# A change to a kernel

A Trainium2 kernel in raw Bass. Each change is traced through the code before it is run; then its result is given, and at the end why.

## The inputs

The reference program's inputs, by name, type and shape:

~~~text
x: float32 [128, 32, 512]
cond_128: float32 [128, 128]
fside_S_0: float32 [32]
L0_cond_weight: float32 [32, 8, 9]
L0_cond_c_weight: float32 [32, 128]
L0_ffn_base_W: float32 [512, 512]
L0_ffn_base_b: float32 [512]
L0_ffn_router_W: float32 [15, 512]
L0_ffn_router_b: float32 [15]
L0_ffn_A: float32 [8, 16, 512]
L0_ffn_B: float32 [8, 512, 16]
L0_ffn_expert_map: int32 [15]
~~~

## The kernel

This version passes the check below. Parts that the changes do not touch are left out, as marked.

~~~python
from contextlib import ExitStack
import concourse.bass as bass
from concourse import mybir
F32 = mybir.dt.float32
BF16 = mybir.dt.bfloat16
F32R = mybir.dt.float32r
I32 = mybir.dt.int32
ALU = mybir.AluOpType
ACT = mybir.ActivationFunctionType
AX_X = mybir.AxisListType.X
P = 128
N, C, L = 128, 32, 512
TAPS, GROUPS, PAD = 9, 4, 4
E, R = 8, 16
ROUTES = 2 * E - 1
TOP = E
LORA_SCALE = 32.0 / 16.0
LOWEST = -3.0e38
CG = C // GROUPS
BP = P // CG
Q = P // CG
TILES = N * C // P
BLK = L // BP
BLKI = BLK + 1
MK = BLK // 2
# ... lines 26 to 32 stand in the diff
FRONT = HR + ROUTES + 1
WIDE = FRONT + L
BANK = 512
HALF = L // 2
XRING = 4
URING = 4
UNROLL = 4
WARM_UP = 6
W_OWN, W_REACH, W_SUM, W_QUARTERS = (1, 2, 4, 7), (0, 3), (9, 10, 5, 8), (11, 6)
W_ALL = 12
COND = N + C + GROUPS + 2 * ROUTES
# ... lines 44 to 46 left out
S_OWN, S_SUM, S_QUARTERS, S_ALL = (0, 1, 5, 8), (2, 3, 6, 9), (4, 7), 10
S_PIECES = ((slice(0, 2), slice(1, 3), (0, 1)), (slice(2, 5), slice(9, 12), (4,)),
            (slice(5, 8), slice(4, 7), (2,)), (slice(8, 10), slice(7, 9), (3,)))
def build(nc, x_first, x_units, x_edges, x_rows, conv_w, wide_w, up_w, base_b, out):
    ctx = ExitStack()
    with ctx:
# ... lines 53 to 61 left out
        conv_hi = sb("conv_hi", [P, S_ALL, P], F32R)
        conv_lo = sb("conv_lo", [P, S_ALL, P], F32R)
        cond_t_sb = cond_in_sb[:, 0:N]
        cond_w_in_sb = cond_in_sb[:, N:N + C].rearrange("p (g o) -> p g o", g=GROUPS)
        conv_b_sb = cond_in_sb[:, N + C:N + C + GROUPS]
        router_b_sb = cond_in_sb[:, N + C + GROUPS:N + C + GROUPS + ROUTES]
        map_sb = cond_in_sb[:, N + C + GROUPS + ROUTES:].bitcast(I32)
        cond_w_sb = sb("cond_w_sb", [P, GROUPS, BP, CG])
        cond_sb = sb("cond_sb", [P, GROUPS, N])
# ... lines 71 to 73 left out
        base_b_sb = sb("base_b_sb", [P, L])
# ... lines 75 to 77 left out
        up_lo = sb("up_lo", [P, L], F32R)
# ... lines 79 to 84 left out
        first_terms = [sb(f"first_terms{i}", [P, 2, Q, MK]) for i in range(START - FIRST)]
        first_edges = sb("first_edges", [P, 2, Q, MK])
        terms = [sb(f"terms{i}", [P, 2, Q, MK]) for i in range(URING)]
        terms_hi = [sb(f"terms_hi{i}", [P, 2, Q, MK], F32R) for i in range(2)]
        terms_lo = [sb(f"terms_lo{i}", [P, 2, Q, MK], F32R) for i in range(2)]
        edges = [sb(f"edges{i}", [P, 2, Q, MK]) for i in range(2)]
        edge_hi = sb("edge_hi", [P, Q, MK], F32R)
        edge_lo = sb("edge_lo", [P, Q, MK], F32R)
# ... lines 93 to 110 left out
        conv_ps = conv_banks[:, :, :].rearrange("p h (j n k) -> p h j n k", j=2, k=MK)
        edge_bank = pb("edge_bank", [P, BANK])
        edge_ps = edge_bank[:, 0:Q * MK].rearrange("p (n k) -> p n k", k=MK)
        odd_bank = pb("odd_bank", [P, BANK])
# ... lines 115 to 117 left out
        cond_ps = edge_bank[:, :].rearrange("p (g n) -> p g n", g=GROUPS)
# ... lines 119 to 121 left out
        wide_in = [sem(f"wide_in{i}") for i in range(RUNS)]
        up_in = sem("up_in")
        base_b_in = sem("base_b_in")
# ... lines 125 to 129 left out
        first_terms_in = [sem(f"first_terms_in{i}") for i in range(START - FIRST)]
        first_edges_in = sem("first_edges_in")
        first_difference = [sem(f"first_difference{i}") for i in range(START - FIRST)]
# ... lines 133 to 138 left out
        up_hi_ready = sem("up_hi_ready")
        up_lo_ready = sem("up_lo_ready")
# ... lines 141 to 146 left out
        xr_loaded = [sem(f"xr_loaded{i}") for i in range(XRING)]
        stored = [sem(f"stored{i}") for i in range(XRING)]
        odd_ready = sem("odd_ready")
        differences_ready = sem("differences_ready")
# ... lines 151 to 154 left out
        edge_lo_ready = sem("edge_lo_ready")
        common_ready = sem("common_ready")
        own_ready = sem("own_ready")
        conv_done = sem("conv_done")
        y_rows_ready = sem("y_rows_ready")
# ... lines 160 to 165 left out
        linear_done = sem("linear_done")
        logits_ready = sem("logits_ready")
        top_ready = sem("top_ready")
# ... lines 169 to 175 left out
        hw_ready = sem("hw_ready")
        hwt_done = sem("hwt_done")
        hw_hi_ready = sem("hw_hi_ready")
        hw_lo_ready = sem("hw_lo_ready")
        out_done = sem("out_done")
        xr_biased = sem("xr_biased")
        out_added = sem("out_added")
# ... lines 183 to 185 left out
        def from_tile(t, least):
            return t >= least
        def up_to_tile(t, most):
            return t <= most
# ... lines 190 to 205 left out
        def _(sync):
            def load_wide(r):
                sync.dma_start(wide_sb[:, r, :], wide_w[:, r, :]).then_inc(wide_in[r], 16)
# ... lines 209 to 224 left out
                    .then_inc(edges_loaded[j], 16)
            for n, rows in enumerate(FIRST_ROWS):
                load_first_x(n, rows)
            load_conv(1)
            load_x(1)
            load_wide(0)
            load_wide(1)
            sync.wait_ge(x_first_in[1], 16)
            load_wide(2)
            load_wide(3)
# ... lines 235 to 251 stand in the diff
            sync.dma_start(xr[1][:, :], x_rows[1]).then_inc(xr_loaded[1], 16)
            load_terms(START + 2, 2)
            load_edges(START // 2 + 1, 1)
# ... lines 255 to 261 stand in the diff
                    i = (k + 1) % XRING
                    if from_tile(t, 3):
                        sync.wait_ge(stored[i], (t - 3 - i) * 4 + 16)
                    sync.dma_start(xr[i][:, :], x_rows[t + 1]).then_inc(xr_loaded[i], 16)
                if up_to_tile(t, TILES - 9):
                    sync.wait_ge(terms_lo_ready, t + 1)
                    load_terms(t + 8, k % URING)
                    if k % 2 == 0:
                        sync.wait_ge(edge_lo_ready, p + 1)
                        load_edges(p + 4, k // 2)
            steps_of(step)
            last = (TILES - 1) % XRING
            sync.wait_ge(out_added, TILES + 1)
# ... lines 275 to 279 left out
        def _(act):
# ... lines 281 to 292 left out
            def conv_high(piece):
# ... lines 294 to 296 left out
                nc.scalar.activation(conv_hi[:, split, :], conv_sb[:, own, :], ACT.Copy)\
                    .then_inc(conv_hi_ready, 1)
            def wide_high(runs):
                for r in runs:
                    act.wait_ge(wide_in[r], 16)
                    nc.scalar.activation(wide_hi[:, r, :], wide_sb[:, r, :], ACT.Copy)\
                        .then_inc(wide_hi_ready, 1)
            def bias_condition(groups, sums):
                act.wait_ge(cond_summed, sums)
# ... lines 306 to 308 left out
            def exponentials(t, k):
                act.wait_ge(top_ready, t + 1)
                nc.scalar.activation(minus_best[k % 2][:, :], top[k % 2][:, 0:1], ACT.Copy,
                                     scale=-1.0).then_inc(best_ready, 1)
                act.wait_ge(best_ready, t + 1)
                nc.scalar.activation(exps[k % 2][:, :], logits[k % 2][:, :], ACT.Exp,
                                     bias=minus_best[k % 2][:, 0:1],
                                     accum_out=total[k % 2][:, :]).then_inc(exps_ready, 1)
            def odd_up(t, i):
                act.wait_ge(terms_loaded[i], (t - START - i) * (16 // URING) + 16)
                if from_tile(t, START + 1):
                    act.wait_ge(differences_ready, t - START)
                nc.scalar.copy(odd_ps, terms[i][:, 1, :, :]).then_inc(odd_ready, 1)
            def terms_high(t, i):
                act.wait_ge(differences_ready, t - START + 1)
                if from_tile(t, START + 2):
                    act.wait_ge(conv_done, t - 1)
                nc.scalar.activation(terms_hi[i % 2][:, :, :, :], terms[i][:, :, :, :], ACT.Copy)\
                    .then_inc(terms_hi_ready, 1)
            def edge_high(p, j):
                act.wait_ge(edge_ready, p - START // 2 + 1)
                if from_tile(p, START // 2 + 1):
                    act.wait_ge(conv_done, p * 2 - 1)
                nc.scalar.activation(edge_hi[:, :, :], edges[j][:, 0, :, :], ACT.Copy)\
                    .then_inc(edge_hi_ready, 1)
            def y_high(t, k, tiles=1):
                act.wait_ge(y_ready, t + 1)
                if from_tile(t, 2):
                    act.wait_ge(linear_done, t - 1)
                nc.scalar.activation(y_hi[k % 2][:, :, :], y[k % 2][:, :, :], ACT.Copy)\
                    .then_inc(y_hi_ready, tiles)
            def hw_high(t, k):
                if from_tile(t, 2):
                    act.wait_ge(out_done, t - 1)
                act.wait_ge(hwt_done, t + 1)
                nc.scalar.activation(hw_hi[k % 2][:, :], hwt_of(t), ACT.Copy)\
                    .then_inc(hw_hi_ready, 1)
            act.wait_ge(cond_in, 16)
            cond_weights(slice(0, 1))
            cond_weights(slice(1, GROUPS))
            bias_condition(range(1), 1)
            conv_high(0)
            wide_high(range(RUNS))
# ... lines 352 to 381 stand in the diff
                        edge_high(p + 2, k // 2)
                if up_to_tile(t, TILES - 6):
                    odd_up(t + 5, (k + 1) % URING)
                if t == 1:
                    conv_high(2)
                    conv_high(3)
            steps_of(step)
            last = (TILES - 1) % XRING
            act.wait_ge(out_added, TILES + 2)
            act.dma_start(out[TILES - 1, :, HALF:], xr[last][:, HALF:]).then_inc(stored[last], 16)
        @block.gpsimd
        def _(pool):
# ... lines 394 to 396 left out
            nc.gpsimd.memset(ident[:, :], 0.0).then_inc(ident_zeroed, 1)
            pool.wait_ge(ident_zeroed, 1)
            nc.gpsimd.affine_select(out=ident[:, :], in_=ident[:, :], compare_op=ALU.not_equal,
                                    fill=1.0, base=0, pattern=[[-1, P]], channel_multiplier=1)\
                .then_inc(ident_ready, 1)
            def conv_low(piece):
                split, own, _ = S_PIECES[piece]
                pool.wait_ge(conv_hi_ready, piece + 1)
                nc.gpsimd.tensor_tensor(conv_lo[:, split, :], conv_sb[:, own, :],
# ... lines 406 to 412 stand in the diff
                pool.wait_ge(terms_hi_ready, t - START + 1)
                nc.gpsimd.tensor_tensor(terms_lo[i % 2][:, :, :, :], terms[i][:, :, :, :],
                                        terms_hi[i % 2][:, :, :, :].bitcast(F32), ALU.subtract)\
                    .then_inc(terms_lo_ready, 1)
            def edge(p, j):
                pool.wait_ge(edges_loaded[j], (p - START // 2 - j) * 8 + 16)
                nc.gpsimd.tensor_tensor(edges[j][:, 0, :, :], edges[j][:, 0, :, :],
                                        edges[j][:, 1, :, :], ALU.subtract).then_inc(edge_ready, 1)
            def edge_low(p, j):
                pool.wait_ge(edge_hi_ready, p - START // 2 + 1)
                nc.gpsimd.tensor_tensor(edge_lo[:, :, :], edges[j][:, 0, :, :],
                                        edge_hi[:, :, :].bitcast(F32), ALU.subtract)\
                    .then_inc(edge_lo_ready, 1)
# ... lines 426 to 430 left out
            def up_low():
                pool.wait_ge(up_scaled_ready, 1)
                pool.wait_ge(up_hi_ready, 1)
                nc.gpsimd.tensor_tensor(up_lo[:, :], up_scaled[:, :], up_hi[:, :].bitcast(F32),
                                        ALU.subtract).then_inc(up_lo_ready, 1)
# ... lines 436 to 438 left out
            nc.gpsimd.tensor_tensor(first_terms[0][:, 0, :, :], first_terms[0][:, 0, :, :],
                                    first_terms[0][:, 1, :, :], ALU.subtract)\
                .then_inc(first_difference[0], 1)
            pool.wait_ge(first_edges_in, 16)
            nc.gpsimd.tensor_tensor(first_edges[:, 0, :, :], first_edges[:, 0, :, :],
                                    first_edges[:, 1, :, :], ALU.subtract)\
                .then_inc(first_edge_ready, 1)
            conv_low(1)
            y_low(1, 1, 2)
# ... lines 448 to 471 stand in the diff
                    if k % 2 == 0:
# ... lines 473 to 478 stand in the diff
            def keep_warm(bank, count):
                for n in range(count):
                    nc.tensor.matmul(bank.rearrange("p (a n) -> p a n", n=P), zeros[:, :],
                                     zeros[:, :].unsqueeze(1).to_broadcast([P, BANK // P, P]),
                                     start=True, stop=True)
            def conv_first(t):
                own, reach = t % 2, 1 - t % 2
                nc.tensor.matmul(first_ps[:, t % 2, :, :], conv_sb[:, W_OWN[t], :],
                                 x_in[t][:, :, own:own + BLK], start=True, stop=False)
# ... lines 488 to 510 stand in the diff
            def linear(t, k, runs, banks=(FRONT_BANK, NEXT_BANK),
                       products=(HIGH, W_REST, Y_REST), last=(RUNS - 1, Y_REST)):
                for r in runs:
                    for product in products:
                        a, w = product
                        for b in banks:
                            columns = (0, FRONT + HALF) if b == FRONT_BANK else (FRONT + HALF, WIDE)
                            mm = nc.tensor.matmul(
                                sums_of(t, k)[:, b, 0:columns[1] - columns[0]], a[k % 2][:, r, :],
                                w[:, r, columns[0]:columns[1]],
                                start=r == 0 and product is HIGH,
                                stop=r == last[0] and product is last[1])
                return mm
            def cond_sums(groups, copies):
                pe.wait_ge(cond_w_ready, copies)
                if groups.start == 1:
                    pe.wait_ge(cond_biased, groups.start)
                if groups.start == 0:
                    pe.wait_ge(cond_in, 16)
                for g in groups:
                    mm = nc.tensor.matmul(cond_ps[:, g, :],
                                          cond_w_sb[:, g, :, :].rearrange("p r o -> p (r o)"),
                                          cond_t_sb[:, :], start=True, stop=True)
                mm.then_inc(cond_summed, 1)
            def turn_hw(t, k):
                if not from_tile(t, 1):
                    pe.wait_ge(odd_ready, 1)
                elif up_to_tile(t, TILES - START - 2):
                    pe.wait_ge(odd_ready, t + 2)
                if not from_tile(t, 1):
                    pe.wait_ge(ident_ready, 1)
                pe.wait_ge(hw_ready, t + 1)
                nc.tensor.transpose(hwt_of(t), hw[k % 2][:, :], ident[:, :])\
# ... lines 544 to 553 stand in the diff
                            first = FRONT if b == FRONT_BANK else 0
                            mm = nc.tensor.matmul(
                                sums_of(t, k)[:, b, first:first + HALF], a[k % 2][:, :],
                                w[:, b * HALF:(b + 1) * HALF], start=False, stop=True,
                                skip_group_check=True)
                    mm.then_inc(out_done, 1)
            pe.wait_ge(zeros_ready, 1)
            keep_warm(wide_ps[1][:, 1, :], WARM_UP)
            pe.wait_ge(conv_w_in[0], 16)
            for n, rows in enumerate(FIRST_ROWS):
                pe.wait_ge(x_first_in[n], 16)
                for j, block in ((W_OWN[0], 0), (W_REACH[0], 1)):
                    if n == 1 and block == 1:
                        cond_sums(range(1), 1)
                    mm = nc.tensor.matmul(first_ps[:, 0, rows, :], conv_sb[:, j, :],
                                          x_in[0][:, rows, block:block + BLK],
                                          start=j == W_OWN[0], stop=j == W_REACH[0])
            mm.then_inc(conv_done, 1)
# ... lines 572 to 574 left out
            cond_sums(range(1, GROUPS - 1), 2)
            def conv_whole(t):
                i, h = t - FIRST, t % 2
                pe.wait_ge(y_rows_ready, t - 1)
                pe.wait_ge(conv_w_in[2 + i], 16)
                pe.wait_ge(first_terms_in[i], 16)
                nc.tensor.matmul(conv_ps[:, h, 0, :, :], conv_sb[:, W_SUM[t], :],
                                 first_terms[i][:, 1, :, :], start=True, stop=True)
                pe.wait_ge(first_difference[i], 1)
                mm = nc.tensor.matmul(conv_ps[:, h, 1, :, :], conv_sb[:, W_OWN[t], :],
                                      first_terms[i][:, 0, :, :], start=True, stop=True)
                if h == 0:
                    pe.wait_ge(cond_biased, GROUPS)
                    pe.wait_ge(first_edge_ready, 1)
                    mm = nc.tensor.matmul(edge_ps, conv_sb[:, W_QUARTERS[t // 2], :],
                                          first_edges[:, 0, :, :], start=True, stop=True)
                mm.then_inc(conv_done, 1)
            def first_step():
                runs = range(RUNS)
                def high(r):
                    pe.wait_ge(wide_hi_ready, r + 1)
                    linear(0, 0, (r,), products=(HIGH,))
                def y_rest(r):
                    linear(0, 0, (r,), products=(Y_REST,))
                def w_rest(r):
                    pe.wait_ge(wide_lo_ready, r + 1)
                    linear(0, 0, (r,), products=(W_REST,))
                pe.wait_ge(y_hi_first, 1)
                high(0)
                cond_sums(range(GROUPS - 1, GROUPS), 2)
                high(1)
# ... lines 606 to 617 stand in the diff
                    linear(0, 0, runs[RUNS - 1:], (bank,), (W_REST,), (RUNS - 1, W_REST))\
                        .then_inc(done, 1)
                conv_whole(2)
            def second_step():
                runs = range(RUNS)
# ... lines 623 to 635 stand in the diff
                    pe.wait_ge(y_rows_ready, TILES)
                    linear(t, k, range(RUNS), (FRONT_BANK,)).then_inc(front_done, 1)
                    turn_hw(t - 1, k - 1)
                    linear(t, k, range(2), (NEXT_BANK,))
                    pe.wait_ge(y_lo_ready, t + 2)
                    pe.wait_ge(out_added, t - 1)
                    linear(t + 1, k + 1, range(RUNS), (FRONT_BANK,)).then_inc(front_done, 1)
                    up(t - 1, k - 1)
                    linear(t, k, range(2, RUNS), (NEXT_BANK,)).then_inc(linear_done, 1)
                elif t == TILES - 1:
                    turn_hw(t - 1, k - 1)
                    linear(t, k, range(3), (NEXT_BANK,))
                    turn_hw(t, k)
                    linear(t, k, range(3, RUNS), (NEXT_BANK,)).then_inc(linear_done, 1)
                    up(t - 1, k - 1, ((FRONT_BANK,), (NEXT_BANK,)))
                else:
                    up(t - 1, k - 1, ((FRONT_BANK,), (NEXT_BANK,)))
            def step(t, k, p, q):
                runs = range(RUNS)
                if t >= TILES - 2:
                    return last_steps(t, k)
                if t == 0:
                    first_step()
                elif t == 1:
                    second_step()
                else:
                    pe.wait_ge(out_added, t - 1)
                    pe.wait_ge(y_hi_ready, t + 1)
                    linear(t, k, runs, (FRONT_BANK,), (HIGH,))
                    linear(t, k, runs, (FRONT_BANK,), (W_REST,))
                    pe.wait_ge(y_lo_ready, t + 1)
# ... lines 667 to 681 stand in the diff
                    .then_inc(out_added, 1)
            def condition_first(t):
                dve.wait_ge(conv_done, t + 1)
                c = cond_sb[:, t, 0:Q]
                nc.vector.tensor_tensor(
                    y_rows[t % 2][:, :, :, :],
                    first_ps[:, t % 2, :, :].rearrange("p n (k a) -> p n a k", a=2),
                    c.unsqueeze(2).unsqueeze(3).to_broadcast([P, Q, 2, MK]), ALU.add)\
                    .then_inc(y_rows_ready, 1)
            def condition(t, g, q):
                h = g % 2
                shared, other = 1 - h, h
                rows = y_rows[h]
                dve.wait_ge(conv_done, t + 1)
                c = cond_sb[:, g, bass.ds(q * Q, Q)]
                nc.vector.tensor_tensor(rows[:, :, shared, :], conv_ps[:, h, 0, :, :],
                                        c.unsqueeze(2).to_broadcast([P, Q, MK]), ALU.add)\
                    .then_inc(common_ready, 1)
                dve.wait_ge(common_ready, t - FIRST + 1)
                nc.vector.tensor_tensor(rows[:, :, other, :], conv_ps[:, h, 1, :, :],
                                        rows[:, :, shared, :], ALU.add).then_inc(own_ready, 1)
            def reach(t, g):
                h = g % 2
                shared = 1 - h
                rows = y_rows[h]
                reached = slice(EDGE, P) if h == 0 else slice(0, EDGE)
                dve.wait_ge(own_ready, t - FIRST + 1)
                nc.vector.tensor_tensor(rows[reached, :, shared, :], edge_ps[reached],
                                        rows[reached, :, shared, :], ALU.add)\
                    .then_inc(y_rows_ready, 1)
            def difference(t, i):
                dve.wait_ge(odd_ready, t - START + 1)
                nc.vector.tensor_tensor(terms[i][:, 0, :, :], terms[i][:, 0, :, :], odd_ps,
                                        ALU.subtract).then_inc(differences_ready, 1)
            def choose(t, k):
                i = k % 2
                dve.wait_ge(front_done, t + 1)
                nc.vector.tensor_tensor(logits[i][:, :], sums_of(t, k)[:, 0, HR:HR + ROUTES],
                                        router_b_sb[:, :], ALU.add).then_inc(logits_ready, 1)
            def best(t, k):
                i = k % 2
                nc.vector.max(top[i][:, :], logits[i][:, :]).then_inc(top_ready, 1)
            def mark(t, k):
                i = k % 2
                nc.vector.match_replace(rest_of(t, k), top[i][:, :], logits[i][:, :], LOWEST)\
                    .then_inc(rest_ready, 1)
            def weigh(t, k):
                i = k % 2
                dve.wait_ge(exps_ready, t + 1)
                dve.wait_ge(rest_ready, t + 1)
                nc.vector.scalar_tensor_tensor(out=weight_of(t, k), in0=rest_of(t, k),
                                               scalar=LOWEST, in1=exps[i][:, :],
                                               op0=ALU.is_equal, op1=ALU.mult)\
                    .then_inc(weight_ready, 1)
                nc.vector.reciprocal(inv[i][:, :], total[i][:, :]).then_inc(inv_ready, 1)
                dve.wait_ge(weight_ready, t + 1)
                nc.vector.tensor_tensor(spread[i][:, :, :], is_expert[:, :, :],
                                        weight_of(t, k).unsqueeze(1).to_broadcast([P, E, ROUTES]),
                                        ALU.mult).then_inc(spread_ready, 1)
                dve.wait_ge(spread_ready, t + 1)
                nc.vector.tensor_reduce(expert_w[i][:, :], spread[i][:, :, :], AX_X, ALU.add)\
                    .then_inc(expert_w_ready, 1)
                if from_tile(t, 2):
                    dve.wait_ge(hwt_done, t - 1)
                dve.wait_ge(inv_ready, t + 1)
                dve.wait_ge(expert_w_ready, t + 1)
                nc.vector.scalar_tensor_tensor(
                    out=hw[i][:, :].rearrange("p (e r) -> p e r", e=E),
                    in0=sums_of(t, k)[:, 0, 0:HR].rearrange("p (e r) -> p e r", e=E),
                    scalar=inv[i][:, 0:1],
                    in1=expert_w[i][:, :].unsqueeze(2).to_broadcast([P, E, R]),
                    op0=ALU.mult, op1=ALU.mult).then_inc(hw_ready, 1)
            def turn(t, k):
                dve.wait_ge(y_rows_ready, t + 1)
                if from_tile(t, 3):
                    dve.wait_ge(y_lo_ready, t - 1)
                nc.vector.transpose(
                    y[k % 2][:, :, :].rearrange("p r (n o) -> p n r o", n=Q),
                    y_rows[k % 2][:, :, :, :].rearrange("p n a k -> p n (a k)"))\
                    .then_inc(y_ready, 1)
            def hw_low(t, k):
                dve.wait_ge(hw_hi_ready, t + 1)
                if from_tile(t, 2):
                    dve.wait_ge(out_done, t - 1)
                nc.vector.tensor_tensor(hw_lo[k % 2][:, :], hwt_of(t),
                                        hw_hi[k % 2][:, :].bitcast(F32), ALU.subtract)\
                    .then_inc(hw_lo_ready, 1)
# ... lines 769 to 786 left out
            turn(0, 0)
# ... lines 788 to 792 left out
            dve.wait_ge(cond_biased, 2)
            condition_first(1)
            turn(1, 1)
            choose(0, 0)
            dve.wait_ge(logits_ready, 1)
            best(0, 0)
            dve.wait_ge(top_ready, 1)
            mark(0, 0)
            dve.wait_ge(first_terms_in[1], 16)
# ... lines 802 to 822 stand in the diff
                    dve.wait_ge(top_ready, 2)
# ... lines 824 to 836 stand in the diff
                    choose(t, k)
                    dve.wait_ge(logits_ready, t + 1)
                    best(t, k)
                    dve.wait_ge(top_ready, t + 1)
                    mark(t, k)
                    weigh(t, k)
                    hw_low(t - 1, k - 1)
                    add_out(t - 2, (k - 2) % UNROLL)
                    return
                if t == TILES:
                    hw_low(t - 1, k - 1)
# ... lines 848 to 866 stand in the diff
            for t in range(TILES - 2, TILES):
                for b in range(2):
                    half = xr[t % XRING][:, b * HALF:(b + 1) * HALF]
                    dve.wait_ge(out_done, TILES - 1 + (t - TILES + 2) * 2 + b)
                    nc.vector.tensor_tensor(half, linear_sums(t, t % UNROLL)[:, b, :], half,
                                            ALU.add).then_inc(out_added, 1)
def kernel(x, cond_128, fside_S_0, L0_cond_weight, L0_cond_c_weight, L0_ffn_base_W, L0_ffn_base_b,
           L0_ffn_router_W, L0_ffn_router_b, L0_ffn_A, L0_ffn_B, L0_ffn_expert_map):
    import numpy as np
    from concourse import bacc
    from concourse.bass_utils import run_bass_kernel_spmd
    x = np.asarray(x)
    quads = np.pad(x, ((0, 0), (0, 0), (PAD + BP // 2, 2 * BP)))
    quads = quads.reshape(N // Q, Q, GROUPS, CG, -1).transpose(0, 2, 1, 3, 4)
    blocks = []
    for g in range(GROUPS):
        first = (1 - g % 2) * BP // 2
        own = quads[:, g, :, :, first:first + BLKI * BP].reshape(N // Q, Q, CG, BLKI, BP)
        blocks.append(own.transpose(0, 4, 2, 1, 3).reshape(N // Q, P, Q, BLKI))
    blocks = np.stack(blocks, axis=1)
    units, edges = [], []
    for g in range(0, GROUPS, 2):
        even, odd = blocks[:, g], blocks[:, g + 1]
        units += [np.stack([even[..., 0:BLK:2], even[..., 1:BLK:2]], axis=2),
                  np.stack([odd[..., 2:BLKI:2], odd[..., 1:BLKI:2]], axis=2)]
        edges.append(np.stack([
            np.concatenate([even[:, :EDGE, :, 2:BLKI:2], odd[:, EDGE:, :, 0:BLK:2]], axis=1),
            np.concatenate([even[:, :EDGE, :, 1:BLK:2], odd[:, EDGE:, :, 1:BLKI:2]], axis=1)],
            axis=2))
    units = np.stack(units[:GROUPS], axis=1).reshape(TILES, P, 2, Q, MK)
    edges = np.stack(edges, axis=1).reshape(TILES // 2, P, 2, Q, MK)
    w = np.asarray(L0_cond_weight)
    conv = np.zeros((W_ALL, BP, CG, BP, CG), w.dtype)
    for g in range(GROUPS):
        own_w = w[g * CG:(g + 1) * CG].transpose(2, 1, 0)
        later = g % 2 * BP // 2
        for s in range(BP):
            for r in range(BP):
                tap = s - r + later
                if 0 <= tap < TAPS:
                    conv[W_OWN[g], s, :, r] = conv[W_SUM[g], s, :, r] = own_w[tap]
                tap += BP if g % 2 == 0 else -BP
                if 0 <= tap < TAPS:
                    for i in W_REACH[g:g + 1] + (W_SUM[g], W_QUARTERS[g // 2]):
                        conv[i, s, :, r] = own_w[tap]
    def by_position(a):
        a = np.asarray(a).reshape(-1, MK, 2, BP // 4, RUNS)
        return a.transpose(3, 2, 1, 4, 0).reshape(P, RUNS, -1)
    columns = [by_position(L0_ffn_A), by_position(L0_ffn_router_W), by_position(L0_ffn_base_W)]
    columns[1] = np.pad(columns[1], ((0, 0), (0, 0), (0, FRONT - HR - ROUTES)))
    given = {
        "x_first": blocks[0, 0:FIRST],
        "x_units": units[FIRST:],
        "x_edges": edges[FIRST // 2:],
        "x_rows": x.reshape(N // Q, Q, GROUPS, CG, L).transpose(0, 2, 1, 3, 4).reshape(TILES, P, L),
        "conv_w": np.concatenate([np.asarray(cond_128).T, np.asarray(L0_cond_c_weight).T,
                                  np.tile(np.asarray(fside_S_0).reshape(GROUPS, CG).T, (BP, 1)),
                                  np.tile(np.asarray(L0_ffn_router_b), (P, 1)),
                                  np.tile(np.asarray(L0_ffn_expert_map).view(np.float32), (P, 1)),
                                  conv.reshape(W_ALL, P, P).transpose(1, 0, 2).reshape(P, -1)],
# ... lines 927 to 933 stand in the diff
    for name, a in given.items():
        a = np.ascontiguousarray(a)
        arrays[name] = a
        args.append(nc.dram_tensor(name, a.shape, mybir.dt.from_np(a.dtype),
                                   kind="ExternalInput").ap())
    out = nc.dram_tensor("out", (TILES, P, L), F32, kind="ExternalOutput").ap()
    build(nc, *args, out)
    r = run_bass_kernel_spmd(nc, [arrays], core_ids=[0])
    rows = r.results[0]["out"].reshape(N // Q, GROUPS, Q, CG, L)
    return rows.transpose(0, 2, 1, 3, 4).reshape(N, C, L)
~~~

## The check

Each version is built for the chip and then run in the instruction-level simulator with its race detector on. The run must end, and the outputs must be finite and agree with the reference within bounds. A version can fail by a data race, a semaphore race, a deadlock, NaN or inf, wrong values, a read of memory that it has not written, or a refusal by the build. The simulator fills memory that was never written with NaN and refuses most reads of bytes that still belong to an earlier tile.

## Change 1, to the kernel above

~~~diff
--- before.py
+++ after.py
@@ -26,7 +26,7 @@
 EDGE = P // 2
 START = 4
 FIRST = 2
-LATE = 12
+POST = 4
 FIRST_ROWS = (slice(0, Q // 2), slice(Q // 2, Q))
 RUNS = BP // 4
 HR = E * R
@@ -235,17 +235,17 @@
             sync.wait_ge(x_loaded[1], 16)
             load_conv(2)
             load_first_terms(0)
-            sync.wait_ge(wide_in[0], 16)
+            sync.wait_ge(wide_in[1], 16)
             sync.dma_start(first_edges[:, :, :, :], x_edges[0]).then_inc(first_edges_in, 16)
             load_conv(4)
-            sync.wait_ge(wide_in[1], 16)
+            sync.wait_ge(wide_in[2], 16)
             load_conv(3)
             load_first_terms(1)
-            sync.wait_ge(wide_in[2], 16)
+            sync.wait_ge(wide_in[3], 16)
             load_terms(START, 0)
             load_edges(START // 2, 0)
             sync.dma_start(up_sb[:, :], up_w).then_inc(up_in, 16)
-            sync.dma_start(base_b_sb[:, :], base_b.partition_broadcast(P)).then_inc(base_b_in, 16)
+            sync.dma_start(base_b_sb[:, :], base_b).then_inc(base_b_in, 16)
             sync.dma_start(xr[0][:, :], x_rows[0]).then_inc(xr_loaded[0], 16)
             load_terms(START + 1, 1)
             sync.wait_ge(first_terms_in[1], 16)
@@ -255,7 +255,10 @@
             load_terms(START + 3, 3)
             def step(t, k, p, q):
                 if from_tile(t, 2):
-                    sync.wait_ge(out_added, t - 1 if t < TILES else t)
+                    if up_to_tile(t, POST + 1):
+                        sync.wait_ge(xr_biased, t - 1)
+                    else:
+                        sync.wait_ge(out_added, t - 1 if t < TILES else t)
                     sync.dma_start(out[t - 2], xr[(k - 2) % XRING][:, :])\
                         .then_inc(stored[(k - 2) % XRING], 16)
                 if from_tile(t, 1) and up_to_tile(t, TILES - 2):
@@ -352,30 +355,32 @@
             bias_condition(range(1, GROUPS), 3)
             conv_high(1)
             y_high(1, 1, 2)
+            exponentials(0, 0)
             odd_up(START, 0)
-            exponentials(0, 0)
-            terms_high(START, 0)
             act.wait_ge(up_in, 16)
             nc.scalar.activation(up_hi[:, :], up_sb[:, :], ACT.Copy, scale=LORA_SCALE)\
                 .then_inc(up_hi_ready, 1)
             nc.scalar.activation(up_scaled[:, :], up_sb[:, :], ACT.Copy, scale=LORA_SCALE)\
                 .then_inc(up_scaled_ready, 1)
+            terms_high(START, 0)
             edge_high(START // 2, 0)
             def step(t, k, p, q):
                 if t == 0:
                     return
-                if from_tile(t, LATE) and up_to_tile(t, TILES - 2):
+                if from_tile(t, TILES - 3) and up_to_tile(t, TILES - 2):
                     y_high(t + 1, k + 1)
                 if t == TILES - 1:
                     exponentials(t, k)
                 hw_high(t - 1, k - 1)
-                if not from_tile(t, LATE):
+                if t == 1:
+                    act.wait_ge(hw_lo_ready, 1)
+                    odd_up(START + 1, 1)
+                if t == 1 or from_tile(t, START) and up_to_tile(t, TILES - 4):
                     y_high(t + 1, k + 1)
                 if up_to_tile(t, TILES - 2):
                     exponentials(t, k)
-                if t == 1:
-                    act.wait_ge(hw_lo_ready, 1)
-                    odd_up(START + 1, 1)
+                if t == 2 or t == 3:
+                    y_high(t + 1, k + 1)
                 if up_to_tile(t, TILES - 5):
                     terms_high(t + 4, k)
                     if k % 2 == 0:
@@ -406,7 +411,10 @@
                                         conv_hi[:, split, :].bitcast(F32), ALU.subtract)\
                     .then_inc(conv_lo_ready, 1)
             def bias_rows(t, k):
-                pool.wait_ge(xr_loaded[k], (t - k) * 4 + 16)
+                if from_tile(t, POST):
+                    pool.wait_ge(xr_loaded[k], (t - k) * 4 + 16)
+                else:
+                    pool.wait_ge(out_added, t + 1)
                 nc.gpsimd.tensor_tensor(xr[k][:, :], xr[k][:, :], base_b_sb[:, :], ALU.add)\
                     .then_inc(xr_biased, 1)
             def terms_low(t, i):
@@ -448,24 +456,28 @@
             edge(START // 2, 0)
             def step(t, k, p, q):
                 if t == 0:
+                    up_low()
                     terms_low(t + 4, k)
-                    up_low()
-                    pool.wait_ge(base_b_in, 16)
-                    bias_rows(t, k)
                     edge_low(p + 2, k // 2)
                     y_low(t + 2, k + 2)
+                    pool.wait_ge(base_b_in, 16)
+                    bias_rows(0, 0)
                     return
                 if t == 1:
-                    bias_rows(t, k)
                     terms_low(t + 4, k)
                     edge(p + 3, 1 - k // 2)
                     y_low(t + 2, k + 2)
+                    return
+                if t == 2:
+                    terms_low(t + 4, k)
                     conv_low(2)
+                    edge_low(p + 2, k // 2)
                     conv_low(3)
+                    bias_rows(1, 1)
                     return
-                if from_tile(t, 3) and up_to_tile(t, TILES - 2):
+                if up_to_tile(t, TILES - 2):
                     y_low(t + 1, k + 1)
-                if up_to_tile(t, TILES - 1):
+                if from_tile(t, START + 1) and up_to_tile(t, TILES - 1):
                     bias_rows(t, k)
                 if up_to_tile(t, TILES - 5):
                     terms_low(t + 4, k)
@@ -473,6 +485,11 @@
                         edge_low(p + 2, k // 2)
                     elif up_to_tile(t, TILES - 7):
                         edge(p + 3, 1 - k // 2)
+                if t == 3:
+                    bias_rows(2, 2)
+                if t == 4:
+                    bias_rows(3, 3)
+                    bias_rows(4, 0)
             steps_of(step)
         @block.tensor
         def _(pe):
@@ -488,23 +505,28 @@
                 nc.tensor.matmul(first_ps[:, t % 2, :, :], conv_sb[:, W_REACH[t], :],
                                  x_in[t][:, :, reach:reach + BLK], start=False, stop=True)\
                     .then_inc(conv_done, 1)
-            def conv(t, g, p):
+            def products(sums, j, hi, lo):
+                for w, a in ((conv_hi, hi), (conv_lo, hi), (conv_hi, lo)):
+                    mm = nc.tensor.matmul(sums, w[:, j, :], a[:, :, :],
+                                          start=w is conv_hi and a is hi, stop=a is lo)
+                return mm
+            def conv_blocks(t, g):
                 h = g % 2
                 pe.wait_ge(terms_lo_ready, t - START + 1)
-                parts = [(conv_ps[:, h, 0, :, :], S_SUM[g], terms_hi[h][:, 1], terms_lo[h][:, 1]),
-                         (conv_ps[:, h, 1, :, :], S_OWN[g], terms_hi[h][:, 0], terms_lo[h][:, 0])]
                 pe.wait_ge(y_rows_ready, t - 1)
-                if h == 0:
-                    parts.append((edge_ps, S_QUARTERS[g // 2], edge_hi, edge_lo))
                 if t < 2 * START and h == 0:
                     pe.wait_ge(conv_lo_ready, 2 + g // 2 * 2)
-                for n, (sums, j, hi, lo) in enumerate(parts):
-                    if n == 2:
-                        pe.wait_ge(y_rows_ready, t)
-                        pe.wait_ge(edge_lo_ready, p - START // 2 + 1)
-                    for w, a in ((conv_hi, hi), (conv_lo, hi), (conv_hi, lo)):
-                        mm = nc.tensor.matmul(sums, w[:, j, :], a[:, :, :],
-                                              start=w is conv_hi and a is hi, stop=a is lo)
+                products(conv_ps[:, h, 0, :, :], S_SUM[g], terms_hi[h][:, 1], terms_lo[h][:, 1])
+                return products(conv_ps[:, h, 1, :, :], S_OWN[g], terms_hi[h][:, 0],
+                                terms_lo[h][:, 0])
+            def conv_edges(t, g, p):
+                pe.wait_ge(y_rows_ready, t)
+                pe.wait_ge(edge_lo_ready, p - START // 2 + 1)
+                return products(edge_ps, S_QUARTERS[g // 2], edge_hi, edge_lo)
+            def conv(t, g, p):
+                mm = conv_blocks(t, g)
+                if g % 2 == 0:
+                    mm = conv_edges(t, g, p)
                 mm.then_inc(conv_done, 1)
             FRONT_BANK, NEXT_BANK = 0, 1
             HIGH, W_REST, Y_REST = (y_hi, wide_hi), (y_hi, wide_lo), (y_lo, wide_hi)
@@ -544,10 +566,12 @@
                     .then_inc(hwt_done, 1)
             def up(t, k, groups=((FRONT_BANK, NEXT_BANK),)):
                 if not from_tile(t, 1):
-                    pe.wait_ge(up_lo_ready, 1)
+                    pe.wait_ge(up_hi_ready, 1)
                 pe.wait_ge(hw_hi_ready, t + 1)
                 for n, group in enumerate(groups):
                     for a, w in ((hw_hi, up_hi), (hw_hi, up_lo), (hw_lo, up_hi)):
+                        if w is up_lo and not from_tile(t, 1):
+                            pe.wait_ge(up_lo_ready, 1)
                         if a is hw_lo and n == 0:
                             pe.wait_ge(hw_lo_ready, t + 1)
                         for b in group:
@@ -606,12 +630,12 @@
                 pe.wait_ge(y_lo_first, 1)
                 y_rest(0)
                 y_rest(1)
+                w_rest(0)
                 high(2)
                 y_rest(2)
-                w_rest(0)
+                w_rest(1)
                 high(3)
                 linear(0, 0, (3,), products=(Y_REST,), last=(RUNS - 1, W_REST))
-                w_rest(1)
                 w_rest(2)
                 pe.wait_ge(wide_lo_ready, RUNS)
                 for bank, done in ((FRONT_BANK, front_done), (NEXT_BANK, linear_done)):
@@ -623,13 +647,14 @@
                 pe.wait_ge(y_hi_ready, 2)
                 linear(1, 1, runs, (FRONT_BANK,), (HIGH,))
                 linear(1, 1, runs, (FRONT_BANK,), (W_REST,))
+                conv_whole(3)
                 pe.wait_ge(y_lo_ready, 2)
                 linear(1, 1, runs, (FRONT_BANK,), (Y_REST,)).then_inc(front_done, 1)
-                conv_whole(3)
                 turn_hw(0, 0)
-                linear(1, 1, runs[:3], (NEXT_BANK,))
+                linear(1, 1, runs[:2], (NEXT_BANK,))
                 up(0, 0)
-                linear(1, 1, runs[3:], (NEXT_BANK,)).then_inc(linear_done, 1)
+                linear(1, 1, runs[2:], (NEXT_BANK,)).then_inc(linear_done, 1)
+                conv_blocks(START, 0)
             def last_steps(t, k):
                 if t == TILES - 2:
                     pe.wait_ge(y_lo_ready, t + 1)
@@ -667,15 +692,20 @@
                     linear(t, k, runs, (FRONT_BANK,), (Y_REST,)).then_inc(front_done, 1)
                     turn_hw(t - 1, k - 1)
                     linear(t, k, runs[:2], (NEXT_BANK,))
+                    if t == 2:
+                        conv_edges(START, 0, START // 2).then_inc(conv_done, 1)
                     up(t - 1, k - 1)
                     linear(t, k, runs[2:], (NEXT_BANK,)).then_inc(linear_done, 1)
-                if from_tile(t, 1) and up_to_tile(t, TILES - 4):
+                if from_tile(t, 2) and up_to_tile(t, TILES - 4):
                     conv(t + 3, (k + 3) % GROUPS, p + 2)
             steps_of(step)
         @block.vector
         def _(dve):
             def add_out(t, k):
-                dve.wait_ge(xr_biased, t + 1)
+                if from_tile(t, POST):
+                    dve.wait_ge(xr_biased, t + 1)
+                else:
+                    dve.wait_ge(xr_loaded[k], 16)
                 dve.wait_ge(out_done, t + 1)
                 rows = xr[k][:, :].rearrange("p (b n) -> p b n", b=2)
                 nc.vector.tensor_tensor(rows, linear_sums(t, k), rows, ALU.add)\
@@ -802,21 +832,19 @@
             nc.vector.tensor_tensor(first_terms[1][:, 0, :, :], first_terms[1][:, 0, :, :],
                                     first_terms[1][:, 1, :, :], ALU.subtract)\
                 .then_inc(first_difference[1], 1)
-            difference(START, 0)
             dve.wait_ge(is_expert_ready, 1)
             weigh(0, 0)
+            difference(START, 0)
             dve.wait_ge(cond_biased, GROUPS)
             def step(t, k, p, q):
                 if t == 0:
                     condition(2, 2, 0)
+                    hw_low(0, 0)
                     reach(2, 2)
                     turn(2, 2)
-                    hw_low(0, 0)
                     choose(1, 1)
                     dve.wait_ge(logits_ready, 2)
                     best(1, 1)
-                    condition(3, 3, 0)
-                    reach(3, 3)
                     return
                 if t == 1:
                     add_out(0, 0)
@@ -824,13 +852,40 @@
                     mark(1, 1)
                     difference(START + 1, 1)
                     weigh(1, 1)
+                    condition(3, 3, 0)
+                    reach(3, 3)
+                    return
+                if t == 2:
+                    hw_low(1, 1)
+                    choose(2, 2)
+                    dve.wait_ge(logits_ready, 3)
+                    best(2, 2)
                     turn(3, 3)
+                    add_out(1, 1)
+                    dve.wait_ge(top_ready, 3)
+                    mark(2, 2)
+                    difference(START + 2, 2)
+                    weigh(2, 2)
+                    condition(4, 0, 1)
+                    reach(4, 0)
+                    return
+                if t == 3:
+                    condition(5, 1, 1)
+                    hw_low(2, 2)
+                    choose(3, 3)
+                    dve.wait_ge(logits_ready, 4)
+                    best(3, 3)
+                    turn(4, 0)
+                    reach(5, 1)
+                    add_out(2, 2)
+                    dve.wait_ge(top_ready, 4)
+                    mark(3, 3)
+                    difference(START + 3, 3)
+                    weigh(3, 3)
+                    turn(5, 1)
                     return
                 if up_to_tile(t, TILES - 3):
                     condition(t + 2, (k + 2) % GROUPS, q + (k + 2) // GROUPS)
-                    if from_tile(t, LATE):
-                        reach(t + 2, (k + 2) % GROUPS)
-                        turn(t + 2, k + 2)
                 if up_to_tile(t, TILES - 2):
                     hw_low(t - 1, k - 1)
                 if t == TILES - 1:
@@ -848,19 +903,19 @@
                     return
                 choose(t, k)
                 dve.wait_ge(logits_ready, t + 1)
-                if from_tile(t, LATE) and up_to_tile(t, TILES - 5):
-                    difference(t + 4, k)
                 best(t, k)
-                if not from_tile(t, LATE):
+                if up_to_tile(t, TILES - 3):
                     reach(t + 2, (k + 2) % GROUPS)
+                    if from_tile(t, TILES - 4):
+                        turn(t + 2, k + 2)
                 dve.wait_ge(top_ready, t + 1)
                 if up_to_tile(t, TILES - 3):
                     add_out(t - 1, (k - 1) % UNROLL)
                 mark(t, k)
-                if not from_tile(t, LATE):
+                if up_to_tile(t, TILES - 5):
                     difference(t + 4, k)
                 weigh(t, k)
-                if not from_tile(t, LATE):
+                if up_to_tile(t, TILES - 5):
                     turn(t + 2, k + 2)
             steps_of(step)
             dve.wait_ge(xr_biased, TILES)
@@ -927,7 +982,7 @@
                                  axis=1),
         "wide_w": np.concatenate(columns, axis=2),
         "up_w": np.asarray(L0_ffn_B).transpose(0, 2, 1).reshape(E * R, L),
-        "base_b": np.asarray(L0_ffn_base_b),
+        "base_b": np.tile(np.asarray(L0_ffn_base_b), (P, 1)),
     }
     nc = bacc.Bacc("TRN2", target_bir_lowering=False, num_devices=1)
     arrays, args = {}, []
~~~

### Trace

1. Hunks in order.
- Constants: LATE goes, POST = 4 comes.
- Sync: wide_in waits move up by one; base_b becomes a plain load; for t ≤ 5 stores wait on xr_biased.
- ACT: exponentials(0), odd_up(4), terms_high(4) and y_high are reordered.
- Pool: bias_rows(0..3) now follow the out add; steps 0 to 4 are re-cut.
- PE: conv is split into conv_blocks and conv_edges, tile 4's two halves being issued apart; the up_lo wait moves; first_step and second_step are reordered.
- DVE: add_out waits differ for tiles 0..3; difference(START, 0) moves behind weigh(0, 0); steps 2 and 3 are written out.
- Host: base_b is tiled to (P, L).

2. Is base_b still loaded correctly? `np.tile(..., (P, 1))` gives [128, 512], the shape of `base_b_sb`. It waits on base_b_in before the first bias. This is sound.

3. Could xr be stored or overwritten early? For tile 0, DVE's add_out(0) waits `xr_loaded[k], 16`, Pool's bias_rows(0,0) waits out_added ≥ 1, and the sync store at t = 2 waits xr_biased ≥ 1. At t = 5, tile 3 waits xr_biased ≥ 4. At t = 6, tile 4 waits out_added ≥ 5, and add_out(4) itself waits xr_biased ≥ 5. Pool issues biases as 0 (step 0), 1 (step 2), 2 (step 3), 3 and 4 (step 4), then 5 at step 5, so the count matches tiles. bias_rows(4,0) waits xr_loaded[0] ≥ 4·4+16 = 32, which is the load at sync t = 3, behind stored[0] ≥ 16. The ring holds together.

4. Do Pool's new waits close a cycle? Step 0 ends on out_added ≥ 1 from DVE step 1. That needs out_done 1 from up(0), which needs up_lo (first in Pool step 0), up_hi, hw_hi and hw_lo; all precede. y_low(2) for PE step 2 is also issued before the bias. Pool step 1 ends with y_low(3), needing y_hi_ready 4 from ACT step 2, which needs turn(3) in DVE step 2. Before turn(3), DVE needs front_done 3, and PE needs only y_lo_ready 3, already given. bias_rows(1) needs out_added 2, from DVE step 2 after up(1). PE issues conv_edges(4) before up(1); it wants y_rows_ready 4 (reach(3), end of DVE step 1) and edge_lo_ready 1 (Pool step 0). No cycle appears.

5. Steps 3 and 4: condition(5) needs conv_done 6, from conv(5) at the end of PE step 2, which wants terms_lo_ready 2 (Pool step 1) and y_rows_ready 4. conv(6) in PE step 3 wants terms_lo_ready 3, conv_lo_ready 4 (Pool step 2) and y_rows_ready 6 (reach(5), DVE step 3). ACT's terms_high(6) wants conv_done 5, given by conv_edges(4). bias_rows(3) wants out_added 4, from DVE step 4, whose inputs precede it. These run through.

6. Is tile 4's split safe on PSUM? conv_blocks(4) waits y_rows_ready 3, so condition(2) has left conv bank 0. conv_edges(4) waits y_rows_ready 4, so reach(2) and reach(3) have left edge_bank. Only conv_edges increments, to 5, and condition(4) waits 5, so it also covers the blocks. conv_lo_ready 2 covers S_SUM[0] = 2, S_OWN[0] = 0 and S_QUARTERS[0] = 4. Nothing is left open here.

7. Are linear's sums whole? first_step issues W_REST for runs 0, 1, 2 through w_rest and for run 3 in the loop. HIGH of run 0 still comes first with start. In second_step runs[:2] and runs[2:] cover NEXT_BANK. y turns: 2 (step 0), 3 (step 2), 4 and 5 (step 3), 6 (step 4), then t+2; at the tail TILES-4 and TILES-3 turn early. y_high covers 2 at step 1, 3 and 4 at steps 2 and 3, 5 at step 4, and the last tile at step TILES-2. No tile is lost or doubled.

8. The move on DVE of difference(4): now `weigh(0, 0)` and then `difference(START, 0)`. weigh's last instruction increments hw_ready to 1. difference then reads `odd_ps`, in odd_bank. PE's `turn_hw(0, 0)` waits odd_ready 1, ident_ready and `hw_ready, t + 1` = 1, then writes hwt_of(0). Which bank is hwt_of? Its definition is left out. The printed code speaks to it: conv_banks take 2 banks (2·16·16 = 512 columns each), edge_bank 1, odd_bank 1, and wide_ps apparently two pairs, 4 in all; 8 are spent, so hwt shares one. turn_hw waits on odd_ready, a count that only ACT's odd_up writes raise, and ACT waits `hw_lo_ready, 1` before odd_up(5). Both waits make sense if hwt lies beside odd_ps, whose 256 columns leave room.

9. What orders turn_hw(0) against difference(4)? Before the change difference(4) stood ahead of weigh(0) on the in-order DVE queue, so hw_ready 1 came after its read. Now hw_ready 1 comes before it. Other PE waits ahead of turn_hw(0) include y_hi_ready 2, y_lo_ready 2, y_rows_ready 2, first_difference[1] and wide_lo_ready. Printed producers of these precede difference(4) or do not depend on it; differences_ready feeds only ACT's terms_high(4) and odd_up(5), and PE asks for terms_lo_ready only in conv_blocks(4), after the turn. No edge is found.

10. Do later tiles have the same gap? At step 1 difference(5) precedes weigh(1); at step 2 difference(6) precedes weigh(2); at step 3 and in the general step the order is again difference, then weigh. Only tile 0 is exposed. ACT's hw_high(0) read of hwt is likewise unordered with difference(4). The Trainium skill's PSUM page states that two engines on one bank and quadrant collide even at disjoint columns, reads against reads included, so separate columns do not help.

11. Weighing: buffers, counts and progress hold in the traced steps. The one open pair is PE's transpose in turn_hw(0) with DVE's difference(4) on odd_bank, unordered on every schedule if hwt_of is there, as the waits and the bank count indicate. The omitted definition leaves some doubt. The forecast is a PSUM bank conflict reported as a data race.

Verdict before the run: it fails with a data race (chance of passing: 30 in 100).

### Result

The version failed with a data race.

~~~text
PsumBankConflict: PSUM bank conflict (core 0): PE WRITE(odd_bank) and the earlier DVE READ(odd_bank) both use PSUM bank 3, partitions 0-31, and nothing orders them: the earlier instruction is DVE instruction #21 and engine PE is only synchronized with DVE instructions through #20.
Prior Instruction I-2715 : DVE TensorTensor wait:S[odd_ready]>=1 out=[dt.float32@terms0_set:[[512, 128], [1, 256]]] in=[dt.float32@terms0_set:[[512, 128], [1, 256]], dt.float32@odd_bank_set:[[512, 128], [1, 256]]] op=AluOpType.subtract  update:S[differences_ready]++1
Current Instruction I-1204 :  PE Matmult wait:S[hw_ready]>=1 out=[dt.float32@odd_bank_set+256:[[512, 128], [1, 128]]] in=[dt.float32@ident_set:[[128, 128], [1, 128]], dt.float32@hw0_set:[[128, 128], [1, 128]]] start_tensor_calc=True stop_tensor_calc=True is_transpose=True tile_size=(128, 128) tile_position=(0, 0)  update:S[hwt_done]++1
~~~

## Trying a fix

Steps 8 and 9 of the trace found this fault. The prior DVE TensorTensor is `difference(START, 0)`, instruction #21; PE's transpose in `turn_hw(0, 0)` waits `hw_ready` at 1 and is synchronized only through #20. The output `odd_bank_set+256` confirms the shared bank 3.

~~~diff
--- before.py
+++ after.py
@@ -558,4 +558,5 @@
                 if not from_tile(t, 1):
                     pe.wait_ge(odd_ready, 1)
+                    pe.wait_ge(differences_ready, 1)
                 elif up_to_tile(t, TILES - START - 2):
                     pe.wait_ge(odd_ready, t + 2)
~~~

The first `differences_ready` increment comes from the conflicting read itself, so the transpose now follows it, and `weigh(0, 0)` keeps its early place. `difference(START, 0)` needs nothing from `turn_hw(0, 0)`, so no cycle forms. The second increment follows the first through `odd_up(START + 1, 1)`. In steps 1 onward each difference already precedes its `weigh`. The remaining risk is a hidden fault in other reordered lines or a left-out wait, which weighs little. Chance of passing: 87 in 100.

The patched version passed the check.

The passing run confirms that the added wait closes the conflict; the patched version was not run on a chip. The patch cures the fault and keeps `difference(START, 0)` behind `weigh(0, 0)`. The `odd_ready` wait above it is now implied, since the difference itself waits on it. The other place to mend was the order on DVE, at the cost of that move.

## Why change 1 failed

The Trainium skill's PSUM page gives the rule: two engines on one bank and quadrant collide even at disjoint columns. Before the change, `difference(START, 0)` stood ahead of `weigh(0, 0)`, so `hw_ready` covered its read. On the chip an overlap is possible, as DVE goes straight from weigh to the difference; the page reports `PSUM_COLLISION`, status 1004 and wrong data in the colliding read. No run on a chip is shown.

The trace in hindsight. The forecast was right. Step 9 decided it, by setting the increment of `hw_ready` against the new place of the difference. Step 8 rested on the left-out definition of `hwt_of`, inferred from the bank count and the waits; the message settles it. Step 4 also took `y_low`'s wait from left-out lines. It is too narrow in "PE needs only y_lo_ready 3, already given": before `front_done` 3, PE also waits `out_added` 1 and `y_hi_ready` 3, and `conv_blocks(START, 0)` ahead of them waits `terms_lo_ready` 1, `y_rows_ready` 3 and `conv_lo_ready` 2. All of these come from work that does not wait for `turn(3, 3)`, so no cycle follows.

Step 10 is false in "ACT's hw_high(0) read of hwt is likewise unordered with difference(4)": ACT issues `terms_high(START, 0)` earlier, and it waits `differences_ready` 4 - 4 + 1 = 1. Step 9 is too narrow in "feeds only ACT's terms_high(4) and odd_up(5)": every `terms_high`, and every `odd_up` from tile 5, waits on that semaphore, though none of this adds an edge to PE before the turn.

To carry over. When an instruction that reads or writes a PSUM bank is moved behind the one whose increment releases another engine's access to the same bank and quadrant, check whether some other wait still orders the two, even when the columns are disjoint.
